# A change to a kernel

A Trainium2 kernel in raw Bass. Each change is traced through the code before it is run; then its result is given, and at the end why.

## The inputs

From the reference program:

~~~python
kernel_name = 'mk_cond_seq_d2_seqx_r8_5b48ae'
~~~

The reference program's inputs, by name, type and shape:

~~~text
x: float32 [32, 128, 128]
cond_1024: float32 [32, 128]
mask_BxSxSx11_ik0: int32 [32, 128, 128, 11]
L0_cond_W_mod: float32 [128, 768]
L0_cond_b_mod: float32 [768]
L0_cond_W_qkv: float32 [128, 3072]
L0_cond_W_out: float32 [1024, 128]
L0_cond_b_out: float32 [128]
L0_cond_W1: float32 [128, 512]
L0_cond_b1: float32 [512]
L0_cond_W2: float32 [512, 128]
L0_cond_b2: float32 [128]
L1_cond_W_self: float32 [128, 256]
L1_cond_b_self: float32 [128]
L1_cond_w_bias: float32 [11]
L1_cond_b_bias: float32 []
L1_cond_Wq: float32 [2, 128, 128]
L1_cond_bq: float32 [2, 128]
L1_cond_Wk: float32 [2, 128, 128]
L1_cond_bk: float32 [2, 128]
L1_cond_Wout: float32 [2, 16, 8, 128]
L1_cond_bout: float32 [2, 128]
~~~

## The kernel

This version passes the check below. Parts that the changes do not touch are left out, as marked.

~~~python
import numpy as np
import concourse.bass as bass
from concourse import mybir
from contextlib import ExitStack
B, T, D = 32, 128, 128
PAIRS = B // 2
HEADS, DH = 16, 64
INNER = HEADS * DH
CHUNKS = INNER // 128
MLP = 512
MCH = MLP // 128
EPS = 1e-5
QSCALE = DH ** -0.5
NG = 20
L = 11
GH, GD = 16, 8
GSCALE = float(GD) ** -0.5
# ... lines 18 to 23 stand in the diff
ALU = mybir.AluOpType
ACT = mybir.ActivationFunctionType
AX = mybir.AxisListType
class Kept:
    pass
class Programs:
    def __init__(self, sync=None, gpsimd=None, tensor=None, scalar=None, vector=None, **parts):
        self.sync, self.gpsimd, self.tensor, self.scalar, self.vector = sync, gpsimd, tensor, scalar, vector
        self.parts = parts
class Step:
    def __init__(self, half, par):
        self.half, self.par, self.n = half, par, half * 2 + par
def zero_wait(eng, s, value):
    if not isinstance(value, int) or value > 0:
        eng.wait_ge(s, value)
KEPT = 11
def setup_phase(nc, g, a, ctx):
    def sb(name, shape, dt=F32):
        return ctx.enter_context(nc.sbuf_tensor(name, shape, dt))
    def sem(name):
        return ctx.enter_context(nc.semaphore(name))
# ... lines 45 to 54 left out
    rows = sb("rows_sb", [B, ROWS, 128])
# ... lines 56 to 67 left out
    rows_stored = sem("rows_stored")
# ... lines 69 to 97 left out
        for dst, src in kept:
            sp.dma_start(dst, src).then_inc(g.kept_loaded, 16)
    def gpsimd(pool):
        pool.memset(g.ident[:], 0.0).then_inc(ident_steps, 1)
        pool.wait_ge(ident_steps, 1)
        pool.affine_select(out=g.ident[:], in_=g.ident[:], compare_op=ALU.not_equal, fill=1.0, base=0,
                           pattern=[[-1, 128]], channel_multiplier=1).then_inc(ident_steps, 1)
        small = [(b2T[:], a["b2T"]),
                 (b_gate[:], a["b_mod"][ROW_OF * 128:ROW_OF * 128 + 128].partition_broadcast(B)),
                 (b_out[:], a["b_out"].partition_broadcast(B))]
        for dst, src in small:
            pool.dma_start(dst, src).then_inc(small_loaded, 16)
    def store_rows(pool):
        pool.wait_ge(g.row_steps, ROWS)
        pool.dma_start(g.rows_d, rows[:]).then_inc(rows_stored, 16)
        pool.wait_ge(rows_stored, 16)
    def scalar(act):
        act.wait_ge(cond_loaded, 16)
        act.activation(sigT[:], cT[:], ACT.Exp, scale=-1.0).then_inc(sig_exp, 1)
        for n in ORDER:
            act.wait_ge(wqkv_loaded[n], 16)
            cols = slice(n * SPLIT, (n + 1) * SPLIT)
# ... lines 120 to 157 left out
    def tensor(pe):
        pe.wait_ge(silu_steps, 3)
        pe.wait_ge(wmod_loaded, 16)
        for n, j in enumerate(COL_OF):
            last = pe.matmul(col_ps[:, n, :], w_mod[:, j, :], siluT[:], start=True, stop=True)
        last.then_inc(cols_ready, 1)
        pe.matmul(row_ps[:, 0, :], siluT[:], w_mod[:, ROW_OF, :], start=True, stop=True)
        pe.wait_ge(wself_loaded, 16)
        pe.matmul(row_ps[:, 1, :], cT[:], g.w_self[:, 1, :], start=True, stop=True).then_inc(rows_ready, 1)
        pe.wait_ge(ident_steps, 2)
# ... lines 168 to 174 stand in the diff
        return ctx.enter_context(nc.semaphore(name))
    x_in = sb("x_in", [128, 2, D])
    gate = sb("gate_msa", [128, 2, D])
    gate_b = sb("gate_b_out", [128, 2, D])
    x_gb = sb("x_gb", [128, 2, D])
    stats = sb("ln_stats", [128, 2, 6])
    meanvar = sb("ln_meanvar", [128, 2, 2])
    rstd = sb("ln_rstd", [128, 2])
# ... lines 183 to 189 stand in the diff
    v = sb("v", [128, 2, INNER])
    neg_max = sb("neg_max", [128, 2, 8])
    p = sb("p", [128, 2, 8, T])
    p_sum = sb("p_sum", [128, 2, 8])
# ... lines 194 to 200 stand in the diff
    proj_ps = [g.bank[3][:, 512 * n:512 * n + 512] for n in range(2)]
    x_loaded = sem("x_loaded")
    residual_loaded = sem("residual_loaded")
    x1_stored = g.x1_stored
# ... lines 205 to 208 left out
    xhat_ready = sem("xhat_ready")
# ... lines 210 to 215 stand in the diff
    max_ready = sem("max_ready")
    exp_done = sem("exp_done")
    rsum_ready = sem("rsum_ready")
    p_ready = sem("p_ready")
    turn_full = [sem(f"turn_full{n}") for n in range(2)]
    turn_saved = [sem(f"turn_saved{n}") for n in range(2)]
    x1_ready = sem("x1_ready")
    V1, XT, OUT, QK0, QK1, V0 = ((0, 1), 2, 3, (4, 5, 6, 7), (8, 9, 11, 12), (10, 13))
    TASKS = 14
# ... lines 225 to 233 left out
        done = [(j, t) for j in range(-1, i + 1) for t in range(k % 2, TASKS, 2) if in_body(j, t)]
        return sum(1 for task in done if task <= (i, k))
    def wait_saved(eng, i, k):
        eng.wait_ge(proj_saved[k % 2], task_count(i, k))
    def wait_bank(eng, i, k):
        zero_wait(eng, proj_saved[k % 2], task_count(i, k) - 1)
    def more(i, k):
        return not isinstance(i, int) or 0 <= i + k < PAIRS
    def run_bodies(eng, body):
        body(0)
        with eng.Fori(1, PAIRS - 2) as i:
# ... lines 245 to 259 stand in the diff
        def rstd_of(i):
            pool.wait_ge(ln_stats_made, i * 4 + 4)
# ... lines 262 to 291 stand in the diff
        pool.wait_ge(x1_ready, PAIRS)
        pool.dma_start(g.x1_p[PAIRS - 1], x1[:]).then_inc(x1_stored, 16)
    def tensor(pe):
        def turn_x(i):
            pe.wait_ge(xhat_ready, i * 2 + 4)
            wait_bank(pe, i, XT)
            for b in range(2):
                last = pe.transpose(proj_ps[0][:, b * T:b * T + T], xhat[:, b, :], g.ident[:])
# ... lines 300 to 418 left out
        project_v(-1, V0[1], 0, 1)
# ... lines 420 to 425 stand in the diff
            act.wait_ge(proj_full[k % 2], task_count(i, k))
            act.activation(dst, proj_ps[k % 2], ACT.Copy).then_inc(proj_saved[k % 2], 1)
# ... lines 428 to 435 left out
        def exps(i, unit, first, count):
# ... lines 437 to 439 left out
            for m in range(first, first + count):
                j, e = m // 2, m % 2
                act.activation(p[:, par, m, :], s_ps[par][:, e, j, :], ACT.Exp,
                               bias=neg_max[:, par, 4 * e + j:4 * e + j + 1],
                               accum_out=p_sum[:, par, m:m + 1]).then_inc(exp_done, 1)
        def body(i):
            nxt = more(i, 1)
            save_turned(i, 0)
# ... lines 448 to 453 stand in the diff
            if nxt:
# ... lines 455 to 487 left out
    def vector(dve):
# ... lines 489 to 495 left out
        def ln_apply(i):
            dve.wait_ge(ln_rstd_made, i + 1)
            for b in range(2):
                dve.tensor_scalar(xhat[:, b, :], x_in[:, b, :], meanvar[:, b, 0:1], rstd[:, b:b + 1],
                                  ALU.subtract, ALU.mult).then_inc(xhat_ready, 1)
        def modulate(i):
            dve.tensor_copy(shsc[:], g.modT[:, bass.ds(i * 2 + 2, 2), 0:2]
                            if not isinstance(i, int) else g.modT[:, 2 * i + 2:2 * i + 4, 0:2]
# ... lines 504 to 533 stand in the diff
        def save_oT(i, unit):
            half, b = unit // 2, unit % 2
            dve.wait_ge(turn_full[0], i * 8 + (2 * unit + 2))
            dve.tensor_copy(oT[:, b, 4 * half:4 * half + 4, :].rearrange("p c t -> p (c t)"),
                            t_ps[0]).then_inc(turn_saved[0], 1)
        def residual(i):
# ... lines 540 to 567 stand in the diff
                dve.wait_ge(ln_stats_made, i * 4 + 10)
# ... lines 569 to 583 stand in the diff
        for n in range(2):
# ... lines 585 to 601 left out
        ln_aggregate()
# ... lines 603 to 614 stand in the diff
def step_from(s, k):
    return Step(s.half + (s.par + k) // 2, (s.par + k) % 2)
def more(s, k):
    return not isinstance(s.n, int) or 0 <= s.n + k < PAIRS
def ffn_phase(nc, g, ctx, graph):
    def sb(name, shape, dt=F32):
        return ctx.enter_context(nc.sbuf_tensor(name, shape, dt))
    def sem(name):
        return ctx.enter_context(nc.semaphore(name))
    def sems(name):
        return [sem(f"{name}{n}") for n in range(2)]
    x_in = sb("f_x_in", [128, 2, 2, D])
# ... lines 627 to 636 left out
    xT = sb("f_xT", [128, 2, T])
    xT_hi = sb("f_xT_hi", [128, 2 * T], F32R)
    xT_lo = sb("f_xT_lo", [128, 2 * T], F32R)
# ... lines 640 to 645 left out
    x_loaded, res_loaded = sems("f_x_loaded"), sems("f_res_loaded")
# ... lines 647 to 652 left out
    xhat_ready = sem("f_xhat_ready")
# ... lines 654 to 657 left out
    xT_split = sem("f_xT_split")
# ... lines 659 to 661 left out
    gated = sem("f_gated")
    turned_back = sem("f_turned_back")
    x2_ready = sem("f_x2_ready")
    def run_bodies(eng, body, start_graph):
        for n in range(-1, 4):
            body(Step(n // 2, n % 2))
        with eng.Fori(2, PAIRS // 2 - 2) as r:
            body(Step(r, 0))
            body(Step(r, 1))
        for n in range(PAIRS - 4, PAIRS + 2):
            if n == PAIRS and start_graph:
                start_graph(eng)
            body(Step(n // 2, n % 2))
    def sync(sp):
        def load_x(s):
            sp.dma_start(x_in[:, s.par], g.x1_p[s.n]).then_inc(x_loaded[s.par], 16)
        def body(s):
            if more(s, 4):
                sp.wait_ge(xhat_ready, step_from(s, 2).n * 2 + 2)
                load_x(step_from(s, 4))
        sp.wait_ge(g.x1_stored, 2 * 16)
        load_x(Step(0, 0))
        load_x(Step(0, 1))
        sp.wait_ge(g.x1_stored, PAIRS * 16)
        body(Step(-1, 0))
        run_bodies(sp, body, None)
    def gpsimd(pool, first=False):
        def load_res(s):
            pool.dma_start(x_res[:, s.par], g.x1_p[s.n]).then_inc(res_loaded[s.par], 16)
        def rstd_of(s):
            pool.wait_ge(meanvar_made, s.n * 2 + 2)
            pool.tensor_tensor(rstd[:], meanvar[:, :, 1], ln_const[:, 0], ALU.add).then_inc(var_eps, 1)
# ... lines 694 to 698 left out
        def body(s):
            if more(s, 2):
                rstd_of(step_from(s, 2))
            if more(s, -2):
                store(step_from(s, -2))
                if more(s, 0):
                    load_res(s)
        if first:
# ... lines 707 to 709 left out
            body(Step(-1, 0))
# ... lines 711 to 717 stand in the diff
            zero_wait(pe, modulated, s.n)
# ... lines 719 to 743 left out
        def body(s):
            if more(s, 0):
                hidden(s, 0)
            if more(s, 1):
                turn(step_from(s, 1))
            if more(s, 0):
                hidden(s, 2)
            if more(s, -2):
                turn_back(step_from(s, -2))
            if more(s, -1):
                output(step_from(s, -1))
# ... lines 755 to 780 left out
        def body(s):
            if more(s, 0):
                gelu(s, 0)
            if more(s, 1):
                modulate(step_from(s, 1))
            if more(s, 0):
                gelu(s, 2)
            if more(s, -1):
                gate(step_from(s, -1))
        run_bodies(act, body, graph.parts["save_first"])
    def vector(dve, first=False):
# ... lines 792 to 799 left out
        def normalise(s):
            dve.wait_ge(rstd_made, s.n + 1)
            for b in range(2):
                dve.tensor_scalar(xhat[:, b, :], x_in[:, s.par, b, :], meanvar[:, b, 0:1], rstd[:, b:b + 1],
                                  ALU.subtract, ALU.mult).then_inc(xhat_ready, 1)
# ... lines 805 to 820 left out
        def body(s):
            if more(s, 2):
                moments(step_from(s, 2))
            if more(s, 1):
                copy_cols(mod_cols, step_from(s, 1), mod_cols_ready)
            if more(s, -1):
                copy_cols(gate_cols, step_from(s, -1), gate_cols_ready)
            if more(s, -2):
                residual(step_from(s, -2))
            if more(s, 1):
                split(step_from(s, 1))
            if more(s, 2):
                normalise(step_from(s, 2))
# ... lines 834 to 837 left out
    return Programs(sync=sync, gpsimd=gpsimd, tensor=tensor, scalar=scalar, vector=vector,
                    rstd_first=lambda pool: gpsimd(pool, True), normalise_first=lambda dve: vector(dve, True))
def graph_phase(nc, g, ctx):
    def sb(name, shape, dt=F32):
        return ctx.enter_context(nc.sbuf_tensor(name, shape, dt))
    def sem(name):
        return ctx.enter_context(nc.semaphore(name))
    def sems(name):
        return [sem(f"{name}{n}") for n in range(2)]
    HC = 128 // NG
    KC = HC * NG
# ... lines 849 to 871 stand in the diff
    self_nat = sb("g_self", [128, 2, 2, D])
    self_b = sb("g_self_b", [128, 2, 2, D])
    b_gsum = sb("g_b_sum", [128, D])
    xT = sb("g_xT", [128, 2 * T])
# ... lines 876 to 890 left out
    aff_ps = [g.bank[n][:].rearrange("p (d c) -> p d c", d=2)[:, :, 0:HM]
              .rearrange("p d (h m) -> p d h m", h=GH) for n in range(2)]
    out_ps = [g.bank[n][:, 0:2 * GH * GW].rearrange("p (d h v) -> p d h v", d=2, h=GH) for n in range(2)]
# ... lines 894 to 907 stand in the diff
    self_b_ready = sem("g_self_b_ready")
    kv6_ready = sem("g_kv6_ready")
    misc_full = sems("g_misc_full")
    misc_saved = sems("g_misc_saved")
# ... lines 912 to 916 left out
    exp_done = sem("g_exp_done")
    wT_full = sems("g_wT_full")
    wT_saved = sems("g_wT_saved")
    out_full = sem("g_out_full")
    r_sum_ready = sem("g_r_sum_ready")
    o_ready = sem("g_o_ready")
# ... lines 923 to 935 stand in the diff
        eng.wait_ge(misc_full[k % 2], task_count(s, k))
        return misc_ps[k % 2], misc_saved[k % 2]
    def wait_free(eng, s, k):
        zero_wait(eng, misc_saved[k % 2], task_count(s, k) - 1)
        return misc_ps[k % 2], misc_full[k % 2]
    def run_bodies(eng, body, start=-1):
        for n in range(start, 4):
            body(Step(n // 2, n % 2))
        with eng.Fori(2, PAIRS // 2 - 2) as r:
            body(Step(r, 0))
            body(Step(r, 1))
        for n in range(PAIRS - 4, PAIRS + 1):
# ... lines 948 to 955 stand in the diff
        steps = 1
        for c in range(GCH):
            heads = min(HC, GH - c * HC)
            part = v_mask[:, c * HC:c * HC + heads, :]
            for base, mult, step_h in ((0, 1, -NG), (NG - 1, -1, NG)):
# ... lines 961 to 963 left out
                steps += 1
# ... lines 965 to 976 stand in the diff
                dve.tensor_copy(v_block[:, n, b, :, :, GD],
                                v_mask[:, :, 0].unsqueeze(1).broadcast_to([KC, 2, GH]))
        dve.tensor_scalar(q_bias[:], g.gqk_b[:, 0:2], GSCALE, None, ALU.mult)
        dve.tensor_tensor(b_gsum[:], g.b_gout[:, 0:D], g.b_gout[:, D:2 * D], ALU.add).then_inc(consts_set, 1)
    def sync(sp):
        def load(s):
# ... lines 983 to 1001 stand in the diff
            sp.wait_ge(g.x2_stored[n], 16)
            load(Step(0, n))
        for n in range(2):
# ... lines 1005 to 1011 stand in the diff
            pool.tensor_tensor(k_block[:, s.par, b], g.blockmask[:].rearrange("p (h m) -> p h m", h=GH).unsqueeze(1)
                               .broadcast_to([128, 2, GH, NG]),
                               kT[:, :, b, :].unsqueeze(2).broadcast_to([128, 2, GH, NG]),
                               ALU.mult).then_inc(k_block_ready, 1)
        def sum_outputs(s):
            pool.wait_ge(o_ready, unit_count(s, 1))
            pool.tensor_tensor(o_sum[:], o[:, s.par, :, 0, :], o[:, s.par, :, 1, :],
                               ALU.add).then_inc(o_added, 1)
            pool.wait_ge(o_added, s.n * 2 + 1)
            pool.tensor_tensor(o_sum[:], o_sum[:], self_b[:, s.par], ALU.add).then_inc(o_added, 1)
        def add_output_bias(s):
            zero_wait(pool, o_added, s.n * 2 - 2)
# ... lines 1024 to 1033 stand in the diff
        def load_res(s):
            pool.dma_start(x_res[:, s.par], g.x2_p[s.n]).then_inc(res_loaded[s.par], 16)
        def body(s):
            if more(s, 1):
                block_keys(step_from(s, 1), 0)
                block_keys(step_from(s, 1), 1)
            if more(s, -1):
# ... lines 1041 to 1055 stand in the diff
            pool.wait_ge(g.x2_stored[n], 16)
# ... lines 1057 to 1060 left out
    def tensor(pe, first=False):
# ... lines 1062 to 1073 left out
        def turn_self(s):
            bank, full = wait_free(pe, s, SELFT)
            for b in range(2):
                last = pe.transpose(bank[:, b * T:b * T + T], self_nat[:, s.par, b, :], g.ident[:])
            last.then_inc(full, 1)
        def keys(s):
            wait_saved(pe, s, SELFT)
            bank, full = wait_free(pe, s, K)
# ... lines 1082 to 1095 stand in the diff
            for d in range(2):
                last = pe.matmul(bank[:, d * 2 * T:d * 2 * T + 2 * T], g.gqk_w[:, d, :],
                                 selfT[:].rearrange("p b t -> p (b t)"), start=True, stop=True)
            last.then_inc(full, 1)
        def values(s, b):
            pe.wait_ge(kv6_ready, s.n + 1)
            bank, full = wait_free(pe, s, V[b])
# ... lines 1103 to 1135 left out
        def body(s):
# ... lines 1137 to 1143 stand in the diff
            if nxt:
# ... lines 1145 to 1162 left out
        if first:
            turn_x(zero)
            self_features(zero)
            turn_self(zero)
            return
# ... lines 1168 to 1181 stand in the diff
        def save_selfT(s):
            src, saved = wait_full(act, s, SELFT)
            act.activation(selfT[:].rearrange("p b t -> p (b t)"), src[:, 0:2 * T], ACT.Copy).then_inc(saved, 1)
# ... lines 1185 to 1214 left out
        def body(s):
            here, nxt, second = more(s, 0), more(s, 1), more(s, 2)
            if nxt:
                save_k(step_from(s, 1))
            if here:
# ... lines 1220 to 1235 stand in the diff
                save_selfT(step_from(s, 2))
            if nxt:
# ... lines 1238 to 1245 stand in the diff
        run_bodies(act, body)
    def vector(dve, first=False):
        def sum_rows(s):
            dve.wait_ge(x_loaded[s.par], s.half * 16 + 16)
# ... lines 1250 to 1253 left out
        def add_self_terms(s):
            dve.wait_ge(nonzero_ready, s.n + 1)
            dve.wait_ge(q_row_loaded[s.par], s.half * 16 + 16)
            for b in range(2):
                dve.scalar_tensor_tensor(out=self_add[:, b, :], in0=q_row[:, s.par, b, :],
                                         scalar=nonzero[:, b:b + 1], in1=g.b_self[:], op0=ALU.mult,
                                         op1=ALU.add).then_inc(self_add_ready, 1)
        def save_self(s):
            dve.wait_ge(self_add_ready, s.n * 2 + 2)
            zero_wait(dve, self_b_ready, s.n - 1)
# ... lines 1264 to 1284 stand in the diff
                              src[0:KC, 0:2 * GH * GD].rearrange("p (d h v) -> p d h v", d=2, h=GH),
# ... lines 1286 to 1295 stand in the diff
            dve.wait_ge(biased, unit_count(s, b))
            dve.reduce_max(by_head(w_max[:, b]), aff_ps[b], AX.X).then_inc(max_ready, 1)
# ... lines 1298 to 1300 left out
        def invert_sums(s, b):
            dve.wait_ge(out_full, unit_count(s, b))
            dve.reciprocal(r_sum[:, b], out_ps[b][:, :, :, GD]).then_inc(r_sum_ready, 1)
# ... lines 1304 to 1308 left out
        def finish(s):
# ... lines 1310 to 1312 left out
            flat = lambda t: t.rearrange("p b f -> p (b f)")
            dve.scalar_tensor_tensor(out=flat(y[:, s.par]), in0=flat(o_sum[:]), scalar=0.0,
                                     in1=flat(x_res[:, s.par]), op0=ALU.max, op1=ALU.add).then_inc(y_ready, 1)
        def body(s):
            here, nxt, second = more(s, 0), more(s, 1), more(s, 2)
# ... lines 1318 to 1326 stand in the diff
            if second:
# ... lines 1328 to 1345 left out
        if first:
# ... lines 1347 to 1349 left out
            save_self(zero)
            return
# ... lines 1352 to 1358 stand in the diff
        def sb(name, shape, dt=F32):
            return ctx.enter_context(nc.sbuf_tensor(name, shape, dt))
# ... lines 1361 to 1366 left out
        g.x_p, g.x1_p, g.x2_p, g.out_p = of_pairs(a["x"]), of_pairs(x1_d), of_pairs(x2_d), of_pairs(a["out"])
        g.rows_p = g.rows_d.rearrange("(i b) r f -> i b r f", b=2)
        g.adj = a["mask"]
        g.ident = sb("ident", [128, 128])
# ... lines 1371 to 1384 left out
        g.w_bias = sb("w_bias_sb", [128, L])
        g.b_bias = sb("b_bias_sb", [128, 1])
        g.blockmask = sb("blockmask", [128, GH * NG])
        g.kept_loaded = ctx.enter_context(nc.semaphore("kept_loaded"))
        g.row_steps = ctx.enter_context(nc.semaphore("row_steps"))
        g.split_ready = ctx.enter_context(nc.semaphore("split_ready"))
# ... lines 1391 to 1402 stand in the diff
                attention.sync(sp)
                ffn.sync(sp)
# ... lines 1405 to 1458 left out
~~~

## The check

Each version is built for the chip and then run in the instruction-level simulator with its race detector on. The run must end, and the outputs must be finite and agree with the reference within bounds. A version can fail by a data race, a semaphore race, a deadlock, NaN or inf, wrong values, a read of memory that it has not written, or a refusal by the build. The simulator fills memory that was never written with NaN and refuses most reads of bytes that still belong to an earlier tile.

## Change 1, to the kernel above

~~~diff
--- before.py
+++ after.py
@@ -18,6 +18,8 @@
 NEG = -9000000000000000.0
 ROWS = 3
 COLS = 6
+BM = 2 * NG
+ROWCH = B * NG // 128
 F32 = mybir.dt.float32
 F32R = mybir.dt.float32r
 I32 = mybir.dt.int32
@@ -168,7 +170,84 @@
     return Programs(sync=sync, gpsimd=gpsimd, tensor=tensor, scalar=scalar, store_rows=store_rows,
                     make_silu=make_silu, save_columns=save_columns, save_rows=save_rows, split=split,
                     split_w1=split_w1)
-def attention_phase(nc, g, ctx, setup, ffn, graph):
+def edge_phase(nc, g, ctx):
+    def sem(name):
+        return ctx.enter_context(nc.semaphore(name))
+    TS = T // PAIRS
+    CELLS = BM + ROWCH * TS
+    raw = g.early[:, 0:CELLS * L].bitcast(I32).rearrange("p (r l) -> p r l", l=L)
+    val = g.early[:, CELLS * L:2 * CELLS * L].rearrange("p (r l) -> p r l", l=L)
+    off = g.early[:, 0:PAIRS * BM]
+    by_step = g.sums[:].rearrange("p w (j i k) -> p w j i k", j=CELLS // TS, k=TS)
+    cells_loaded = sem("e_cells_loaded")
+    cells_cast = sem("e_cells_cast")
+    cells_summed = sem("e_cells_summed")
+    cells_weighted = sem("e_cells_weighted")
+    labels_summed = sem("e_labels_summed")
+    sums_turned = sem("e_sums_turned")
+    off_made = sem("e_off_made")
+    adj_p = g.adj.rearrange("(i b) t m l -> i b t m l", b=2)
+    MAIN = 16
+    REST = NG - MAIN
+    LOADS = 1 + ROWCH
+    def sums_of(i, which):
+        at = bass.ds(i * TS, TS) if not isinstance(i, int) else slice(i * TS, i * TS + TS)
+        return g.sums[:, which].rearrange("p (j t) -> p j t", j=CELLS // TS)[:, :, at]
+    def load(sp, i):
+        toks = bass.ds(i * TS, TS) if not isinstance(i, int) else slice(i * TS, i * TS + TS)
+        sp.dma_start(raw[:, 0:BM, :].rearrange("p r l -> p (r l)"),
+                     adj_p[i][:, :, 0:NG, :].rearrange("b t m l -> t b (m l)")).then_inc(cells_loaded, 16)
+        for c in range(ROWCH):
+            dst = raw[:, BM + c * TS:BM + c * TS + TS, :].rearrange("p t l -> p (t l)")
+            rows = g.adj[8 * c:8 * c + 8, 0:MAIN, toks, :] if c < 4 else g.adj[:, MAIN:NG, toks, :]
+            sp.dma_start(dst, rows.rearrange("b m t l -> b m (t l)")).then_inc(cells_loaded, 16)
+    def cast(act, i):
+        act.wait_ge(cells_loaded, i * (16 * LOADS) + 16 * LOADS)
+        zero_wait(act, labels_summed, i)
+        act.activation(val, raw, ACT.Copy).then_inc(cells_cast, 1)
+    def sum_cells(dve, i):
+        dve.wait_ge(cells_cast, i + 1)
+        dve.reduce_sum(sums_of(i, 0), val.rearrange("p (j k) l -> p j k l", k=TS), AX.X).then_inc(cells_summed, 1)
+    def weigh(pool, i):
+        pool.wait_ge(cells_summed, i + 1)
+        pool.tensor_tensor(val, val, g.w_bias[:].unsqueeze(1).broadcast_to([128, CELLS, L]),
+                           ALU.mult).then_inc(cells_weighted, 1)
+    def sum_labels(dve, i):
+        dve.wait_ge(cells_weighted, i + 1)
+        dve.reduce_sum(sums_of(i, 1), val.rearrange("p (j k) l -> p j k l", k=TS), AX.X).then_inc(labels_summed, 1)
+    def wait_raw_free(sp, i):
+        sp.wait_ge(cells_cast, i)
+    def turn_sums(pe):
+        pe.wait_ge(labels_summed, PAIRS)
+        for which in range(2):
+            for c in range(ROWCH):
+                last = pe.transpose(g.bank[which][:, c * T:c * T + T],
+                                    g.sums[:, which, PAIRS * BM + c * T:PAIRS * BM + c * T + T], g.ident[:])
+        last.then_inc(sums_turned, 1)
+    def make_bias(dve):
+        from_cells = lambda which: by_step[:, which, 0:BM // TS].rearrange("p j i k -> p i j k")
+        in_cells = lambda t: t.rearrange("p (i j k) -> p i j k", i=PAIRS, k=TS)
+        by_row = lambda t, m: t.rearrange("p (i b m) -> p i b m", b=2, m=m)
+        from_rows = lambda bank: [(by_row(bank[:, 0:4 * T], MAIN), slice(0, MAIN)),
+                                  (by_row(bank[:, 4 * T:5 * T], REST), slice(MAIN, NG))]
+        dve.tensor_scalar(in_cells(off), from_cells(0), 0.0, NEG, ALU.is_le, ALU.mult).then_inc(off_made, 1)
+        dve.wait_ge(off_made, 1)
+        dve.scalar_tensor_tensor(out=in_cells(g.sums[:, 0, 0:PAIRS * BM]), in0=from_cells(1), scalar=g.b_bias[:],
+                                 in1=in_cells(off), op0=ALU.add, op1=ALU.add).then_inc(g.edges_made, 1)
+        dve.wait_ge(g.edges_made, 1)
+        dve.wait_ge(sums_turned, 1)
+        for src, at in from_rows(g.bank[0]):
+            last = dve.tensor_scalar(by_row(off, NG)[:, :, :, at], src, 0.0, NEG, ALU.is_le, ALU.mult)
+        last.then_inc(off_made, 1)
+        dve.wait_ge(off_made, 2)
+        for src, at in from_rows(g.bank[1]):
+            last = dve.scalar_tensor_tensor(out=by_row(g.sums[:, 1, 0:PAIRS * BM], NG)[:, :, :, at], in0=src,
+                                            scalar=g.b_bias[:], in1=by_row(off, NG)[:, :, :, at], op0=ALU.add,
+                                            op1=ALU.add)
+        last.then_inc(g.edges_made, 1)
+    return Programs(load=load, wait_raw_free=wait_raw_free, cast=cast, sum_cells=sum_cells, weigh=weigh, sum_labels=sum_labels,
+                    turn_sums=turn_sums, make_bias=make_bias)
+def attention_phase(nc, g, ctx, setup, ffn, graph, edges):
     def sb(name, shape, dt=F32):
         return ctx.enter_context(nc.sbuf_tensor(name, shape, dt))
     def sem(name):
@@ -183,7 +262,6 @@
     ln_const = sb("ln_const", [128, 2, 2])
     xhat = sb("xhat", [128, 2, D])
     shsc = sb("shift_scale", [128, 2, 2])
-    xT = sb("xT_mod", [128, 2, T])
     xT_hi = sb("xT_hi", [128, 2 * T], F32R)
     xT_lo = sb("xT_lo", [128, 2 * T], F32R)
     qk = g.wide[:].rearrange("p (c w b t) -> p c w b t", c=CHUNKS, w=2, b=2)
@@ -194,7 +272,6 @@
     p_rsum = sb("p_rsum", [128, 2, 8])
     pT = sb("pT", [128, 8, T])
     oT = sb("oT", [128, 2, CHUNKS, T])
-    gated = sb("gated", [128, 2, D])
     x1 = sb("x1", [128, 2, D])
     s_ps = [g.bank[n][:].rearrange("p (e j k) -> p e j k", e=2, j=4) for n in range(2)]
     t_ps = [g.bank[2][:, 512 * n:512 * n + 512] for n in range(2)]
@@ -210,6 +287,7 @@
     x_gb_ready = sem("x_gb_ready")
     shsc_ready = sem("shsc_ready")
     xT_split = sem("xT_split")
+    gated = sem("gated")
     proj_full = [sem(f"proj_full{n}") for n in range(2)]
     proj_saved = [sem(f"proj_saved{n}") for n in range(2)]
     scores_ready = sem("scores_ready")
@@ -245,15 +323,29 @@
             body(i)
         body(PAIRS - 2)
         body(PAIRS - 1)
+    def load_x(eng, i):
+        eng.dma_start(x_in[:], g.x_p[i]).then_inc(x_loaded, 16)
+    def load_residual(eng, i):
+        for dst, src in ((x_gb, g.x_p[i]), (gate, g.rows_p[i][:, 0, :].partition_broadcast(128)),
+                         (gate_b, g.rows_p[i][:, 1, :].partition_broadcast(128))):
+            eng.dma_start(dst[:], src).then_inc(residual_loaded, 16)
     def sync(sp):
+        def body(i):
+            if more(i, 2):
+                sp.wait_ge(xhat_ready, i * 2 + 4)
+                load_x(sp, i + 2)
+            if more(i, -1):
+                sp.wait_ge(x1_ready, i)
+                sp.dma_start(g.x1_p[i - 1], x1[:]).then_inc(x1_stored, 16)
+                load_residual(sp, i)
+            if more(i, 1):
+                edges.parts["wait_raw_free"](sp, i + 1)
+                edges.parts["load"](sp, i + 1)
         setup.sync(sp)
+        sp.wait_ge(g.split_ready, 6)
+        edges.parts["load"](sp, 0)
+        run_bodies(sp, body)
     def gpsimd(pool):
-        def load_x(i):
-            pool.dma_start(x_in[:], g.x_p[i]).then_inc(x_loaded, 16)
-        def load_residual(i):
-            for dst, src in ((x_gb, g.x_p[i]), (gate, g.rows_p[i][:, 0, :].partition_broadcast(128)),
-                             (gate_b, g.rows_p[i][:, 1, :].partition_broadcast(128))):
-                pool.dma_start(dst[:], src).then_inc(residual_loaded, 16)
         def add_bias(i):
             pool.wait_ge(residual_loaded, i * 48 + 48)
             pool.tensor_tensor(x_gb[:], x_gb[:], gate_b[:], ALU.add).then_inc(x_gb_ready, 1)
@@ -262,30 +354,40 @@
             pool.tensor_tensor(rstd[:], meanvar[:, :, 1], ln_const[:, 0], ALU.add).then_inc(ln_var_eps, 1)
             pool.wait_ge(ln_var_eps, i + 1)
             pool.tensor_tensor(rstd[:], rstd[:], ln_const[:, 1], ALU.pow).then_inc(ln_rstd_made, 1)
+        def normalise(i, unit):
+            par = unit % 2
+            pool.wait_ge(rsum_ready, i * 4 + (unit + 1))
+            for grp in range(2):
+                heads = slice(4 * grp, 4 * grp + 4)
+                pool.tensor_tensor(p[:, par, heads, :], p[:, par, heads, :],
+                                   p_rsum[:, par, heads].unsqueeze(2).broadcast_to([128, 4, T]),
+                                   ALU.mult).then_inc(p_ready, 1)
         def body(i):
-            if more(i, 2):
-                pool.wait_ge(xhat_ready, i * 2 + 4)
-                load_x(i + 2)
+            normalise(i, 1)
+            edges.parts["weigh"](pool, i)
+            normalise(i, 2)
             if more(i, -1):
-                pool.wait_ge(x1_ready, i)
-                pool.dma_start(g.x1_p[i - 1], x1[:]).then_inc(x1_stored, 16)
-                load_residual(i)
                 pool.wait_ge(x1_stored, i * 16)
                 add_bias(i)
+            normalise(i, 3)
             if more(i, 2):
                 rstd_of(i + 2)
-        load_x(0)
+            if more(i, 1):
+                normalise(i, 4)
+        load_x(pool, 0)
         setup.gpsimd(pool)
         pool.memset(ln_const[:, 0], EPS).then_inc(ln_const_set, 1)
         pool.memset(ln_const[:, 1], -0.5).then_inc(ln_const_set, 1)
         pool.wait_ge(ln_const_set, 2)
         rstd_of(0)
         pool.wait_ge(xhat_ready, 2)
-        load_x(1)
+        load_x(pool, 1)
         rstd_of(1)
         setup.parts["store_rows"](pool)
-        load_residual(0)
+        load_residual(pool, 0)
         add_bias(0)
+        normalise(0, 0)
+        pool.wait_ge(g.kept_loaded, KEPT * 16)
         run_bodies(pool, body)
         graph.parts["mask_values"](pool)
         ffn.parts["rstd_first"](pool)
@@ -420,6 +522,7 @@
         pe.wait_ge(g.kept_loaded, KEPT * 16)
         pe.wait_ge(g.split_ready, 7)
         run_bodies(pe, body)
+        edges.parts["turn_sums"](pe)
         project_out(PAIRS)
     def scalar(act):
         def save(i, k, dst):
@@ -448,6 +551,7 @@
             save_v(i, V1[0], 1, 0)
             save_v(i, V1[1], 1, 1)
             exps(i, 2, 0, 8)
+            edges.parts["cast"](act, i)
             if nxt:
                 save_qk(i, QK0[0])
             save_turned(i, 1)
@@ -504,30 +608,24 @@
                             ).then_inc(shsc_ready, 1)
             dve.wait_ge(shsc_ready, i + 2)
             dve.wait_ge(proj_full[0], task_count(i, XT))
-            for b in range(2):
-                last = dve.tensor_scalar(xT[:, b, :], proj_ps[0][:, b * T:b * T + T], shsc[:, b, 1:2],
+            xT = proj_ps[0][:, 0:2 * T]
+            for b in range(2):
+                last = dve.tensor_scalar(xT[:, b * T:b * T + T], xT[:, b * T:b * T + T], shsc[:, b, 1:2],
                                          shsc[:, b, 0:1], ALU.mult, ALU.add)
             last.then_inc(proj_saved[0], 1)
-            flat = xT[:].rearrange("p b t -> p (b t)")
             wait_saved(dve, i, XT)
-            dve.tensor_copy(xT_hi[:], flat).then_inc(xT_split, 1)
+            dve.tensor_copy(xT_hi[:], xT).then_inc(xT_split, 1)
             dve.wait_ge(xT_split, i * 2 + 3)
-            dve.tensor_tensor(xT_lo[:], flat, xT_hi[:].bitcast(F32), ALU.subtract).then_inc(xT_split, 1)
+            dve.tensor_tensor(xT_lo[:], xT, xT_hi[:].bitcast(F32), ALU.subtract).then_inc(xT_split, 1)
         def row_max(i, unit):
             par = unit % 2
             dve.wait_ge(scores_ready, i * 4 + (unit + 1))
             dve.tensor_reduce(out=neg_max[:, par, :].rearrange("p (e j) -> p e j", e=2), in_=s_ps[par],
                               op=ALU.max, axis=AX.X, negate=True).then_inc(max_ready, 1)
-        def normalise(i, unit, grp):
+        def invert_sums(i, unit):
             par = unit % 2
-            if grp == 0:
-                dve.wait_ge(exp_done, i * 32 + (8 * unit + 8))
-                dve.reciprocal(p_rsum[:, par, :], p_sum[:, par, :]).then_inc(rsum_ready, 1)
-                dve.wait_ge(rsum_ready, i * 4 + (unit + 1))
-            for m in range(4 * grp, 4 * grp + 4):
-                last = dve.tensor_scalar(p[:, par, m, :], p[:, par, m, :], p_rsum[:, par, m:m + 1],
-                                         None, ALU.mult)
-            last.then_inc(p_ready, 1)
+            dve.wait_ge(exp_done, i * 32 + (8 * unit + 8))
+            dve.reciprocal(p_rsum[:, par, :], p_sum[:, par, :]).then_inc(rsum_ready, 1)
         def save_turned(i, unit):
             dve.wait_ge(turn_full[0], i * 8 + (2 * unit + 1))
             dve.tensor_copy(pT[:, 0:4, :].rearrange("p m t -> p (m t)"), t_ps[0]).then_inc(turn_saved[0], 1)
@@ -540,28 +638,29 @@
             flat = lambda t: t[:].rearrange("p b f -> p (b f)")
             dve.wait_ge(x_gb_ready, i)
             dve.wait_ge(proj_full[1], task_count(i, OUT))
-            dve.tensor_tensor(flat(gated), proj_ps[1][:, 0:2 * D], flat(gate),
-                              ALU.mult).then_inc(proj_saved[1], 1)
-            wait_saved(dve, i, OUT)
-            dve.tensor_tensor(flat(x1), flat(gated), flat(x_gb), ALU.add).then_inc(x1_ready, 1)
+            out = proj_ps[1][:, 0:2 * D]
+            dve.tensor_tensor(out, out, flat(gate), ALU.mult).then_inc(gated, 1)
+            dve.wait_ge(gated, i)
+            dve.tensor_tensor(flat(x1), out, flat(x_gb), ALU.add).then_inc(x1_ready, 1)
         def body(i):
             nxt, second_next = more(i, 1), more(i, 2)
             row_max(i, 2)
+            invert_sums(i, 1)
             save_turned(i, 0)
-            normalise(i, 1, 0)
             if nxt:
                 modulate(i)
-            normalise(i, 1, 1)
+            edges.parts["sum_cells"](dve, i)
             if more(i, -1):
                 residual(i)
             save_oT(i, 0)
+            invert_sums(i, 2)
             row_max(i, 3)
             save_turned(i, 1)
-            normalise(i, 2, 0)
-            normalise(i, 2, 1)
+            edges.parts["sum_labels"](dve, i)
             save_oT(i, 1)
             if second_next:
                 ln_moments(i + 2)
+            invert_sums(i, 3)
             if nxt:
                 row_max(i, 4)
             if second_next:
@@ -569,15 +668,11 @@
             save_turned(i, 2)
             if second_next:
                 ln_aggregate()
-            normalise(i, 3, 0)
-            normalise(i, 3, 1)
             save_oT(i, 2)
             if nxt:
                 row_max(i, 5)
+                invert_sums(i, 4)
             save_turned(i, 3)
-            if nxt:
-                normalise(i, 4, 0)
-                normalise(i, 4, 1)
             if second_next:
                 ln_apply(i + 2)
             save_oT(i, 3)
@@ -603,12 +698,12 @@
         part["split"](dve, 5)
         part["split_w1"](dve)
         row_max(0, 0)
-        normalise(0, 0, 0)
         ln_apply(1)
         row_max(0, 1)
-        normalise(0, 0, 1)
+        invert_sums(0, 0)
         run_bodies(dve, body)
         ffn.parts["normalise_first"](dve)
+        edges.parts["make_bias"](dve)
         graph.parts["set_constants"](dve)
         residual(PAIRS)
     return Programs(sync=sync, gpsimd=gpsimd, tensor=tensor, scalar=scalar, vector=vector)
@@ -711,7 +806,7 @@
             return
         load_res(Step(0, 0))
         load_res(Step(0, 1))
-        run_bodies(pool, body, graph.parts["weigh_first"])
+        run_bodies(pool, body, None)
     def tensor(pe):
         def turn(s):
             pe.wait_ge(xhat_ready, s.n * 2 + 2)
@@ -849,23 +944,9 @@
     GCH = -(-GH // HC)
     HM = GH * NG
     GW = GD + 1
-    BM = 2 * NG
     x_in = sb("g_x_in", [128, 2, 2, D])
     x_res = sb("g_x_res", [128, 2, 2, D])
     q_row = sb("g_q_row", [128, 2, 2, D])
-    a0_raw = sb("g_a0_raw", [128, 2, 2, NG * L], I32)
-    ODD = 64
-    EROWS = ODD + BM
-    LP = (L + 1) // 2
-    a1_raw = g.early[0:EROWS, 0:2 * T * L].bitcast(I32).rearrange("p (n c) -> p n c", n=2)
-    a1_f = sb("g_a1_f", [EROWS, T * L])
-    label_sum = sb("g_label_sum", [EROWS, LP, 2, BM])
-    a0_f = sb("g_a0_f", [128, BM, L])
-    a0_w = sb("g_a0_w", [128, BM, L])
-    cond = sb("g_cond", [128, BM])
-    label = sb("g_label", [128, BM])
-    off = sb("g_off", [128, 2, BM])
-    bias = sb("g_bias", [128, 2, 2, 2, NG])
     row_sum = sb("g_row_sum", [128, 2])
     nonzero = sb("g_nonzero", [128, 2])
     self_add = sb("g_self_add", [128, 2, D])
@@ -894,14 +975,7 @@
     wT_ps = [g.bank[2][:, 512 * n:512 * n + GCH * T] for n in range(2)]
     misc_ps = [g.bank[3][:, 512 * (1 - n):512 * (1 - n) + 512] for n in range(2)]
     x_loaded, res_loaded, q_row_loaded = sems("g_x_loaded"), sems("g_res_loaded"), sems("g_q_row_loaded")
-    a0_loaded, a1_loaded = sems("g_a0_loaded"), sems("g_a1_loaded")
     y_stored = sems("g_y_stored")
-    a0_cast = sem("g_a0_cast")
-    a1_cast = sem("g_a1_cast")
-    weighted = sem("g_weighted")
-    adj_summed = sem("g_adj_summed")
-    off_ready = sem("g_off_ready")
-    bias_ready = sem("g_bias_ready")
     summed = sem("g_summed")
     nonzero_ready = sem("g_nonzero_ready")
     self_add_ready = sem("g_self_add_ready")
@@ -923,13 +997,11 @@
     o_added = sem("g_o_added")
     y_ready = sem("g_y_ready")
     consts_set = sem("g_consts_set")
-    label_sum_cleared = sem("g_label_sum_cleared")
     mask_steps = sem("g_mask_steps")
-    K, ADJ, Q, XT, V, SELF, SELFT = (0, 1, 2, 3, (4, 6), 5, 7)
-    TASKS = 8
-    AHEAD = {K: 1, ADJ: 1, Q: 1, XT: 2, V[0]: 1, V[1]: 1, SELF: 2, SELFT: 2}
+    K, XT, Q, SELF, V, SELFT = (0, 1, 2, 3, (4, 6), 5)
+    PER_PAIR = (4, 3)
     def task_count(s, k):
-        return (s.n - AHEAD[k] + 1) * (TASKS // 2) + k // 2 + (1 if k % 2 == 0 else 4)
+        return s.n * PER_PAIR[k % 2] + (k // 2 + 1)
     def wait_saved(eng, s, k):
         eng.wait_ge(misc_saved[k % 2], task_count(s, k))
     def wait_full(eng, s, k):
@@ -948,8 +1020,10 @@
             body(Step(n // 2, n % 2))
     def unit_count(s, b):
         return s.n * 2 + (b + 1)
-    adj_p = g.adj.rearrange("(i b) t m l -> i b t m l", b=2)
     zero = Step(0, 0)
+    def bias_at(s, b):
+        at = s.n * BM + b * NG
+        return slice(at, at + NG) if isinstance(s.n, int) else bass.ds(at, NG)
     def mask_values(pool):
         pool.memset(v_mask[:], 1.0).then_inc(mask_steps, 1)
         pool.wait_ge(mask_steps, 1)
@@ -965,12 +1039,7 @@
                 pool.wait_ge(mask_steps, steps)
     def set_constants(dve):
         dve.wait_ge(g.kept_loaded, KEPT * 16)
-        dve.memset(label_sum[:], 0.0).then_inc(label_sum_cleared, 1)
-        dve.wait_ge(label_sum_cleared, 1)
-        for j in range(L):
-            at = slice(j % 2 * ODD, j % 2 * ODD + BM)
-            dve.tensor_scalar(label_sum[at, j // 2, 0], g.ident[at, at], g.w_bias[at, j:j + 1], None, ALU.mult)
-            dve.tensor_copy(label_sum[at, j // 2, 1], g.ident[at, at])
+        dve.wait_ge(g.edges_made, 2)
         dve.wait_ge(mask_steps, 1 + 2 * GCH)
         for n in range(2):
             for b in range(2):
@@ -983,19 +1052,9 @@
             sp.dma_start(x_in[:, s.par], g.x2_p[s.n]).then_inc(x_loaded[s.par], 16)
             sp.dma_start(q_row[:, s.par],
                          g.rows_p[s.n][:, 2, :].partition_broadcast(128)).then_inc(q_row_loaded[s.par], 16)
-            for b in range(2):
-                rows = adj_p[s.n][b, 0:NG].rearrange("m t l -> m (t l)")
-                sp.dma_start(a1_raw[b * NG:b * NG + NG, s.par], rows).then_inc(a1_loaded[s.par], 16)
-                sp.dma_start(a1_raw[ODD + b * NG:ODD + b * NG + NG, s.par, 0:T * L - 1],
-                             rows[:, 1:T * L]).then_inc(a1_loaded[s.par], 16)
-            sp.dma_start(a0_raw[:, s.par],
-                         adj_p[s.n][:, :, 0:NG, :].rearrange("b t m l -> t b (m l)")
-                         ).then_inc(a0_loaded[s.par], 16)
         def body(s):
             if more(s, 4):
                 done = step_from(s, 2)
-                sp.wait_ge(a0_cast, done.n + 1)
-                sp.wait_ge(a1_cast, done.n + 1)
                 sp.wait_ge(self_add_ready, done.n * 2 + 2)
                 load(step_from(s, 4))
         for n in range(2):
@@ -1005,7 +1064,7 @@
             sp.wait_ge(g.x2_stored[n], PAIRS // 2 * 16)
         body(Step(-1, 0))
         run_bodies(sp, body)
-    def gpsimd(pool, first=False):
+    def gpsimd(pool):
         def block_keys(s, b):
             if b == 0:
                 wait_saved(pool, s, K)
@@ -1024,10 +1083,6 @@
             wait_saved(pool, s, SELF)
             pool.tensor_tensor(self_b[:, s.par], self_nat[:, s.par],
                                b_gsum[:].unsqueeze(1).broadcast_to([128, 2, D]), ALU.add).then_inc(self_b_ready, 1)
-        def weigh_labels(s):
-            pool.wait_ge(a0_cast, s.n + 1)
-            pool.tensor_tensor(a0_w[:], a0_f[:], g.w_bias[:].unsqueeze(1).broadcast_to([128, BM, L]),
-                               ALU.mult).then_inc(weighted, 1)
         def store(s):
             pool.wait_ge(y_ready, s.n + 1)
             pool.dma_start(g.out_p[s.n], y[:, s.par]).then_inc(y_stored[s.par], 16)
@@ -1041,15 +1096,10 @@
                 sum_outputs(step_from(s, -1))
             if more(s, 1):
                 add_output_bias(step_from(s, 1))
-            if more(s, 2):
-                weigh_labels(step_from(s, 2))
             if more(s, -1):
                 store(step_from(s, -1))
                 if more(s, 1):
                     load_res(step_from(s, 1))
-        if first:
-            weigh_labels(zero)
-            return
         pool.wait_ge(consts_set, 1)
         body(Step(-1, 1))
         for n in range(2):
@@ -1082,14 +1132,6 @@
             for d in range(2):
                 last = pe.matmul(bank[:, d * BM:d * BM + BM], g.gqk_w[:, 2 + d, :],
                                  selfT[:, :, 0:NG], start=True, stop=True)
-            last.then_inc(full, 1)
-        def sum_edges(s):
-            pe.wait_ge(a1_cast, s.n + 1)
-            bank, full = wait_free(pe, s, ADJ)
-            by_label = a1_f[:].rearrange("p (t l) -> p t l", l=L)
-            for j in range(LP):
-                last = pe.matmul(bank[:, 0:2 * BM], by_label[:, :, 2 * j],
-                                 label_sum[:, j].rearrange("p w r -> p (w r)"), start=(j == 0), stop=(j == LP - 1))
             last.then_inc(full, 1)
         def queries(s):
             bank, full = wait_free(pe, s, Q)
@@ -1137,7 +1179,6 @@
             here, nxt, second = more(s, 0), more(s, 1), more(s, 2)
             if nxt:
                 keys(step_from(s, 1))
-                sum_edges(step_from(s, 1))
             if here:
                 turn_w(s, 0)
                 affinity(s, 1)
@@ -1168,14 +1209,6 @@
         pe.wait_ge(consts_set, 1)
         run_bodies(pe, body)
     def scalar(act, first=False):
-        def cast_queries(s):
-            zero_wait(act, adj_summed, s.n * 2)
-            act.wait_ge(a0_loaded[s.par], s.half * 16 + 16)
-            act.activation(a0_f[:].rearrange("p r l -> p (r l)"), a0_raw[:, s.par].rearrange("p b c -> p (b c)"),
-                           ACT.Copy).then_inc(a0_cast, 1)
-        def cast_keys(s):
-            act.wait_ge(a1_loaded[s.par], s.half * 64 + 64)
-            act.activation(a1_f[:], a1_raw[:, s.par], ACT.Copy).then_inc(a1_cast, 1)
         def save_xT(s):
             src, saved = wait_full(act, s, XT)
             act.activation(xT[:], src[:, 0:2 * T], ACT.Copy).then_inc(saved, 1)
@@ -1220,16 +1253,12 @@
                 save_wT(s, 0)
             if nxt:
                 copy_keys(step_from(s, 1))
-            if second:
-                cast_queries(step_from(s, 2))
             if nxt:
                 save_q(step_from(s, 1))
             if second:
                 save_xT(step_from(s, 2))
             if here:
                 weights(s, 1)
-            if second:
-                cast_keys(step_from(s, 2))
             if here:
                 save_wT(s, 1)
             if second:
@@ -1238,8 +1267,6 @@
                 weights(step_from(s, 1), 0)
         if first:
             save_xT(zero)
-            cast_keys(zero)
-            cast_queries(zero)
             save_selfT(zero)
             return
         act.wait_ge(consts_set, 1)
@@ -1264,21 +1291,6 @@
             src, saved = wait_full(dve, s, SELF)
             dve.tensor_tensor(self_nat[:, s.par], src[:, 0:2 * D].rearrange("p (b f) -> p b f", b=2), self_add[:],
                               ALU.add).then_inc(saved, 1)
-        def edge_sums(s):
-            dve.wait_ge(weighted, s.n + 1)
-            dve.reduce_sum(cond[:], a0_f[:], AX.X).then_inc(adj_summed, 1)
-            dve.reduce_sum(label[:], a0_w[:], AX.X).then_inc(adj_summed, 1)
-        def edge_bias(s):
-            dve.wait_ge(adj_summed, s.n * 2 + 1)
-            dve.tensor_scalar(off[:, 0], cond[:], 0.0, NEG, ALU.is_le, ALU.mult).then_inc(off_ready, 1)
-            src, saved = wait_full(dve, s, ADJ)
-            dve.tensor_scalar(off[:, 1], src[:, BM:2 * BM], 0.0, NEG, ALU.is_le, ALU.mult).then_inc(off_ready, 1)
-            dve.wait_ge(adj_summed, s.n * 2 + 2)
-            dve.wait_ge(off_ready, s.n * 2 + 2)
-            for d, sums in ((0, label[:]), (1, src[:, 0:BM])):
-                dve.scalar_tensor_tensor(out=bias[:, s.par, d].rearrange("p b m -> p (b m)"), in0=sums,
-                                         scalar=g.b_bias[:], in1=off[:, d], op0=ALU.add,
-                                         op1=ALU.add).then_inc(saved if d else bias_ready, 1)
         def save_v(s, b):
             src, saved = wait_full(dve, s, V[b])
             dve.tensor_tensor(v_block[:, s.par, b, :, :, 0:GD],
@@ -1286,10 +1298,9 @@
                               v_mask[:].unsqueeze(1).broadcast_to([KC, 2, GH, GD]), ALU.mult).then_inc(saved, 1)
         def add_bias(s, b):
             dve.wait_ge(aff_full, unit_count(s, b))
-            if b == 0:
-                wait_saved(dve, s, ADJ)
             dve.tensor_tensor(aff_ps[b], aff_ps[b],
-                              bias[:, s.par, :, b, :].unsqueeze(2).broadcast_to([128, 2, GH, NG]),
+                              g.sums[:, :, bias_at(s, b)].unsqueeze(2)
+                              .broadcast_to([128, 2, GH, NG]),
                               ALU.add).then_inc(biased, 1)
         def shift_scores(s, b):
             by_head = lambda t: t.rearrange("p (d h) -> p d h", d=2)
@@ -1318,9 +1329,6 @@
             if more(s, -1):
                 invert_sums(step_from(s, -1), 1)
                 save_out(step_from(s, -1), 1)
-            if nxt:
-                edge_sums(step_from(s, 1))
-                edge_bias(step_from(s, 1))
             if here:
                 add_bias(s, 1)
                 shift_scores(s, 1)
@@ -1352,7 +1360,7 @@
         run_bodies(dve, body)
     return Programs(sync=sync, gpsimd=gpsimd, tensor=tensor, scalar=scalar, vector=vector, mask_values=mask_values,
                     set_constants=set_constants,
-                    weigh_first=lambda pool: gpsimd(pool, True), turn_first=lambda pe: tensor(pe, True),
+                    turn_first=lambda pe: tensor(pe, True),
                     save_first=lambda act: scalar(act, True), self_first=lambda dve: vector(dve, True))
 def build(nc, a):
     with ExitStack() as ctx:
@@ -1391,12 +1399,15 @@
         g.x1_stored = ctx.enter_context(nc.semaphore("x1_stored"))
         g.x2_stored = [ctx.enter_context(nc.semaphore(f"x2_stored{n}")) for n in range(2)]
         g.early = sb("early", [128, 3 * INNER])
+        g.sums = sb("edge_sums", [128, 2, PAIRS * BM + ROWCH * T])
+        g.edges_made = ctx.enter_context(nc.semaphore("edges_made"))
         g.wide = sb("wide", [128, CHUNKS * 2 * 2 * T])
         g.bank = [ctx.enter_context(nc.psum_tensor(f"banks{n}", [128, 1024], F32)) for n in range(4)]
         setup = setup_phase(nc, g, a, ctx)
+        edges = edge_phase(nc, g, ctx)
         graph = graph_phase(nc, g, ctx)
         ffn = ffn_phase(nc, g, ctx, graph)
-        attention = attention_phase(nc, g, ctx, setup, ffn, graph)
+        attention = attention_phase(nc, g, ctx, setup, ffn, graph, edges)
         with nc.Block() as block:
             @block.sync
             def _(sp):
~~~

### Trace

1. Hunks in order.
 - Constants: BM = 40, ROWCH = 32*20/128 = 5.
 - New `edge_phase`: raw, val and off as views of `g.early`, sums in `g.sums`, banks 0 and 1, semaphores `e_*`.
 - Attention: `xT` and the `gated` tile removed, a `gated` semaphore added.
 - `sync` now has a body: x loads, x1 stores, residual loads, edge loads.
 - `gpsimd`: `normalise` arrives from the vector engine, plus `weigh`; loads move out.
 - `tensor`: `turn_sums` before `project_out(PAIRS)`. `scalar`: `cast` after `exps(i, 2, 0, 8)`.
 - `vector`: `modulate` and `residual` work in place in PSUM (`proj_ps[0]`, `proj_ps[1]`), `invert_sums` replaces `normalise`, and the edge sums and `make_bias` are added.
 - FFN: `None` replaces `weigh_first`.
 - Graph: per-pair edge work removed, tasks renumbered, bias read from `g.sums`.
 - Build: `g.sums`, `g.edges_made` and the edges programs.

2. Edge shapes. TS = 8 and CELLS = 40 + 5*8 = 80. raw takes columns 0:880 of `early`, val 880:1760, off 0:640; `early` has 3072 columns. `by_step` views 1280 sums as j=10, i=16, k=8, which agrees with `PAIRS*BM + ROWCH*T` = 640 + 640. The copy on ScalarE casts I32 to F32, and the two reductions are on VectorE over SBUF. All are legal operands. The new `g.sums` costs 2*1280*4 = 10,240 bytes a partition, while `g_a1_f` alone (128*11*4 = 5,632) plus `g_a0_f`, `g_a0_w`, `g_a0_raw` and the rest go away, so growth is not a concern.

3. Can one edge load's counts be met by another pair's DMAs? LOADS = 6, so pair i waits for `i*96 + 96`. `load(sp, i + 1)` follows `sp.wait_ge(cells_cast, i + 1)`, and cast i itself waited for all 96 of its pair. Pair 0 gives 96, pair 7 gives 768, pair 15 gives 1536. Only one pair's loads are in flight, so the count is sound. val is rewritten only after `zero_wait(act, labels_summed, i)`, and `sum_labels(i-1)` is the last reader. `sp.wait_ge(g.split_ready, 6)` precedes the first edge load into `early`; the split lines themselves are left out.

4. Does moving loads to `sync` break residual ordering? For i = 1, SP waits `x1_ready` 1, stores x1, then overwrites x_gb, gate and gate_b. `x1_ready` 1 follows `residual(1)`, whose wait on `x_gb_ready` 1 follows the Pool read of gate_b. The later overwrite of x1 by `residual(2)` needs `x_gb_ready` 2, from `add_bias(1)` behind `pool.wait_ge(x1_stored, i * 16)`, that is 16. The order holds through that wait.

5. The moved normalisation. `invert_sums(i, 1)` waits `exp_done` i*32+16; the scalar body holds no exps before `exps(i, 2, 0, 8)`, so unit 1 belongs to earlier code. Pool waits `rsum_ready` i*4+2, multiplies four heads by `p_rsum` twice, and increments `p_ready` once per group, two a unit as before. Both operands are SBUF, legal for GpSimd. Does `sum_cells(i)` placed before `residual(i)` make a cycle? It needs `cast(i)`, which needs `exps(i, 2)` and the V1 saves, tasks 0 and 1, both ahead of OUT = 3. The printed order shows no cycle there.

6. `modulate`. It writes `proj_ps[0]` in place, increments `proj_saved[0]`, and then still reads that bank for `xT_hi` and `xT_lo`. Could the tensor engine overwrite the bank after the increment? The next even task is 4, a QK0 task, which consumes the split x. Whether it waits for both counts of `xT_split` before its first write sits in left-out lines 300 to 418. The suspicion stays open. The two-input subtraction has one PSUM input only, which the Trainium skill's PSUM page allows.

7. `residual`. Before the change the multiply ended with `ALU.mult).then_inc(proj_saved[1], 1)`, and `wait_saved(dve, i, OUT)` waited for that very count. Now the two instructions end with `.then_inc(gated, 1)` and `.then_inc(x1_ready, 1)`. Who now increments `proj_saved[1]` for OUT? In the vector code shown, `modulate` increments `proj_saved[0]`, and scalar's `save` increments `proj_saved[k % 2]` only after its own task's `proj_full`. No new line replaces the lost increment, and the unchanged left-out lines did not count it before either.

8. Does the count still include OUT? `task_count` lists `range(k % 2, TASKS, 2)` filtered by `in_body`, and OUT = 3 is odd. The old code waited on `task_count(i, OUT)` for its own increment, and `residual` still waits `dve.wait_ge(proj_full[1], task_count(i, OUT))`. `task_count` itself is not edited and TASKS is still 14. So every odd task after the first OUT still expects one saved increment for it.

9. Run by hand. Body 0 has no `residual` because `more(0, -1)` is false. Let C be `proj_saved[1]` after task (1, 1). OUT at (1, 3) raises `proj_full[1]` to C+1; `residual(1)` runs, and `proj_saved[1]` stays at C. The next odd task is (1, 5) in QK0, with `task_count(1, 5)` = C+2. By `wait_bank`, PE needs `proj_saved[1] >= C+1`. The only later increment that could supply it is the scalar save of task 5, which waits `proj_full[1]` at C+2, which PE raises only after passing its wait. Neither moves.

10. Can that be escaped if a left-out projection skips `wait_bank`? Consumers use `wait_saved`, for example for the QK results, and that total would remain one short from then on, two short after `residual(2)`. The wait for task 7, the last of QK0, would then have no later supplier until task 9, itself behind that wait. The hang would move, not vanish.

11. `residual`'s own `gated` wait. `residual(1)` increments to 1 and waits for 1; `residual(16)` waits for 16. That closes. Its in-place result has one PSUM input each time.

12. `turn_sums` and `make_bias`. Five 128-column transposes per bank tensor span columns 0:640, with no piece crossing column 512. `make_bias` waits `sums_turned`, then reads banks 0 and 1. Whether the first FFN transpose uses those banks is in left-out lines, so that order is not settled. It comes after the loop in any case.

13. Graph renumbering. XT, SELF and SELFT are tasks 1, 3 and 5, three a pair; K, Q and V are 0, 2, 4 and 6, four a pair. `PER_PAIR = (4, 3)` matches. `bias_at` for pair 15, b = 1 gives 15*40+20 = 620 to 640, inside the sums, and `g.edges_made` 2 is awaited in `set_constants` before that use.

14. Weighing. The in-place reads in `modulate` and the late bank reads are only possible faults that hang on unseen lines. The lost `proj_saved[1]` increment is met on every schedule, in body 1 with the projection after OUT: PE waits for a count that only work behind PE could supply. The forecast is a deadlock in the attention loop.

Verdict before the run: it deadlocks (chance of passing: 5 in 100).

### Result

The version was refused by the build.

~~~text
AssertionError: scalar_tensor_tensor: in0 lowers to [[2560, 128], [8, 16], [128, 5], [1, 8]], which has 3 free dimensions of more than one element; the compiler back end takes at most two besides the partition dimension (contiguous dimensions merge: slice or rearrange the operand so that they do, or issue one scalar_tensor_tensor per outer index) (the compiler back end: "ScalarTensorTensor instruction requires 2D or 3D inputs")
  line 1432, in build: @block.vector
  line 1434, in _: attention.vector(dve)
  line 706, in vector: edges.parts["make_bias"](dve)
  line 235, in make_bias: dve.scalar_tensor_tensor(out=in_cells(g.sums[:, 0, 0:PAIRS * BM]), in0=from_cells(1), scalar=g.b_bias[:],
~~~

## Trying a fix

The message refuses `scalar_tensor_tensor` in `make_bias`: in0, `from_cells(1)`, keeps i at step 8 count 16, j at step 128 count 5 and k at step 1 count 8, three free dimensions where two are allowed. The view by `p i j k`, new in the change, set it off. For one j, i and k of in0 merge into 128 elements, while out and `off` keep two dimensions, so five instructions suffice; one per i would take 16. The later `by_row` calls stay legal, because i and b merge.

Behind the refusal, steps 7 to 9 hold: `residual` no longer raises `proj_saved[1]`. It needs that increment once PSUM has been read. Multiplying into `x1`, already free behind `x_gb_ready`, and adding there supplies it without exposing the bank to a late read.

~~~diff
--- before.py
+++ after.py
@@ -233,6 +233,9 @@
         dve.tensor_scalar(in_cells(off), from_cells(0), 0.0, NEG, ALU.is_le, ALU.mult).then_inc(off_made, 1)
         dve.wait_ge(off_made, 1)
-        dve.scalar_tensor_tensor(out=in_cells(g.sums[:, 0, 0:PAIRS * BM]), in0=from_cells(1), scalar=g.b_bias[:],
-                                 in1=in_cells(off), op0=ALU.add, op1=ALU.add).then_inc(g.edges_made, 1)
+        for j in range(BM // TS):
+            last = dve.scalar_tensor_tensor(out=in_cells(g.sums[:, 0, 0:PAIRS * BM])[:, :, j, :],
+                                            in0=from_cells(1)[:, :, j, :], scalar=g.b_bias[:],
+                                            in1=in_cells(off)[:, :, j, :], op0=ALU.add, op1=ALU.add)
+        last.then_inc(g.edges_made, 1)
         dve.wait_ge(g.edges_made, 1)
         dve.wait_ge(sums_turned, 1)
@@ -288,5 +291,4 @@
     shsc_ready = sem("shsc_ready")
     xT_split = sem("xT_split")
-    gated = sem("gated")
     proj_full = [sem(f"proj_full{n}") for n in range(2)]
     proj_saved = [sem(f"proj_saved{n}") for n in range(2)]
@@ -639,8 +641,8 @@
             dve.wait_ge(x_gb_ready, i)
             dve.wait_ge(proj_full[1], task_count(i, OUT))
-            out = proj_ps[1][:, 0:2 * D]
-            dve.tensor_tensor(out, out, flat(gate), ALU.mult).then_inc(gated, 1)
-            dve.wait_ge(gated, i)
-            dve.tensor_tensor(flat(x1), out, flat(x_gb), ALU.add).then_inc(x1_ready, 1)
+            dve.tensor_tensor(flat(x1), proj_ps[1][:, 0:2 * D], flat(gate),
+                              ALU.mult).then_inc(proj_saved[1], 1)
+            wait_saved(dve, i, OUT)
+            dve.tensor_tensor(flat(x1), flat(x1), flat(x_gb), ALU.add).then_inc(x1_ready, 1)
         def body(i):
             nxt, second_next = more(i, 1), more(i, 2)
~~~

Each bias instruction now has at most two free dimensions, and the fifth still raises `edges_made` once. The OUT task is counted again, so the projection behind it can start. The multiply writes `x1` earlier than the add did, but after the same wait for the previous store. No tile is added. Left open are the late reads of `proj_ps[0]` in `modulate` and the first FFN writes near banks 0 and 1, which rest on unseen lines; success is somewhat more likely than not. Chance of passing: 66 in 100.

The patched version stopped with an error in the simulator.

~~~text
RuntimeError: Attempt to update semaphore #189 x_loaded but it's being used by a software dma
~~~

### A second try, on top of the first

The refusal and the first fault are gone; another one that the refusal hid now shows. The change puts the body's `load_x` on `sync`, yet `load_x(pool, 0)` and `load_x(pool, 1)` had already used `x_loaded` from Pool, whose DMAs are software-generated, as the Trainium skill's DMA page states. Semaphore #189 is then updated by a DMA of the other kind. `residual_loaded` mixes in the same way through `load_residual(pool, 0)`, and `x1_stored` through Pool's last store. Each needs one kind of issuer, and the absolute counts rule out a second semaphore. All of them go to `sync`. The first residual load must wait for `rows_stored`. The last store must follow the first FFN loads, because `residual(PAIRS)` comes after `normalise_first`, so it goes into the FFN's `sync`.

~~~diff
--- before.py
+++ after.py
@@ -68,5 +68,5 @@
     small_loaded = sem("small_loaded")
     b_modT_loaded = sem("b_modT_loaded")
-    rows_stored = sem("rows_stored")
+    rows_stored = g.rows_stored = sem("rows_stored")
     sig_exp = sem("sig_exp")
     silu_steps = sem("silu_steps")
@@ -328,4 +328,8 @@
     def load_x(eng, i):
         eng.dma_start(x_in[:], g.x_p[i]).then_inc(x_loaded, 16)
+    def store_last(eng):
+        eng.wait_ge(x1_ready, PAIRS)
+        eng.dma_start(g.x1_p[PAIRS - 1], x1[:]).then_inc(x1_stored, 16)
+    g.store_last = store_last
     def load_residual(eng, i):
         for dst, src in ((x_gb, g.x_p[i]), (gate, g.rows_p[i][:, 0, :].partition_broadcast(128)),
@@ -344,5 +348,10 @@
                 edges.parts["wait_raw_free"](sp, i + 1)
                 edges.parts["load"](sp, i + 1)
+        load_x(sp, 0)
         setup.sync(sp)
+        sp.wait_ge(xhat_ready, 2)
+        load_x(sp, 1)
+        sp.wait_ge(g.rows_stored, 16)
+        load_residual(sp, 0)
         sp.wait_ge(g.split_ready, 6)
         edges.parts["load"](sp, 0)
@@ -377,5 +386,4 @@
             if more(i, 1):
                 normalise(i, 4)
-        load_x(pool, 0)
         setup.gpsimd(pool)
         pool.memset(ln_const[:, 0], EPS).then_inc(ln_const_set, 1)
@@ -384,8 +392,6 @@
         rstd_of(0)
         pool.wait_ge(xhat_ready, 2)
-        load_x(pool, 1)
         rstd_of(1)
         setup.parts["store_rows"](pool)
-        load_residual(pool, 0)
         add_bias(0)
         normalise(0, 0)
@@ -395,5 +401,4 @@
         ffn.parts["rstd_first"](pool)
         pool.wait_ge(x1_ready, PAIRS)
-        pool.dma_start(g.x1_p[PAIRS - 1], x1[:]).then_inc(x1_stored, 16)
     def tensor(pe):
         def turn_x(i):
@@ -780,4 +785,5 @@
         load_x(Step(0, 0))
         load_x(Step(0, 1))
+        g.store_last(sp)
         sp.wait_ge(g.x1_stored, PAIRS * 16)
         body(Step(-1, 0))
~~~

`x_loaded`, `residual_loaded` and `x1_stored` each have one issuer now, with unchanged counts: 16, 48 and 16 a pair. `sync` waits for `xhat_ready` 2 before the second load and stores the last x1 after both first FFN loads, so neither order closes a cycle in printed code. The chief risk is a wait inside the left-out part of `setup.sync` that needs the second x load. The unseen readers of `proj_ps[0]` and banks 0 and 1 remain a smaller one. Chance of passing: 64 in 100.

The patched version passed the check.

The last run confirms the two patches together. The first alone got past the build and stopped in the simulator; the second was not run alone, and the patched version was not run on a chip. The orders that rest on left-out lines, namely the late reads of `proj_ps[0]`, the first FFN use of banks 0 and 1 and the waits in `setup.sync`, are borne out by this pass only, not by printed code. They cure the faults for the check. The in-place product in `residual` is given up, and x load 1 and edge load 0 queue behind more on `sync`. "The absolute counts rule out a second semaphore" is false for `residual_loaded`, whose wait in `add_bias` is printed, and for `x1_stored`, whose waits are printed too, and for `x_loaded` a guess at left-out lines. Issuing the body's x loads, residual loads and x1 stores from Pool, as before the change, would also leave each of these semaphores with one kind of DMA, but it takes that move back and was not run.

## Why change 1 failed

The rule comes from the message: free dimensions are counted after contiguous neighbours merge. In `from_cells` the j dimension stands between i and k, which would otherwise merge. Before the change the edge bias of each pair used `label[:]`, one contiguous run, and `bias` flattened by `p b m -> p (b m)`.

The first try's run showed a second fault. In this simulator a semaphore that Pool's software DMAs use may not be updated by another kind of DMA. Before the change Pool issued every load and store printed on those semaphores.

The count of OUT is a separate matter: a bank's saved count needs one increment a task, which the multiply of the old `residual` gave. No run tested its loss.

On a chip. The build refuses this version, so no program exists and nothing reaches a chip.

The trace in hindsight. Step 12 went wrong by omission: it checked the transposes and the `sums_turned` wait in `make_bias` but never lowered `in0=from_cells(1)`. Step 2 quoted the view and then wrote "All are legal operands", having looked only at the cast and the reductions.

Step 4 asked whether moving the loads keeps the order, but not which kind of DMA updates each semaphore. The first loads stayed on Pool, and the first try's run stopped there.

The last step put a hang in the loop first, yet a refused operand ends the build before any schedule exists. The lost increment of steps 7 to 9 is well supported by the printed counts, but no run showed it, because the first try restored it together with the operand. The patched version keeps that repair.

To carry over. When a change feeds a rearranged view to `scalar_tensor_tensor`, write its [step, count] list and merge contiguous dimensions; more than two free dimensions left is refused here, though `tensor_scalar` took three. When it moves DMAs to another engine, check that no semaphore is left with both software DMAs and others.
